# A change to a kernel

A Trainium2 kernel in raw Bass. Each change is traced through the code before it is run; then its result is given, and at the end why.

## The inputs

From the reference program:

~~~python
kernel_name = 'mk_audio_tower_d4_tok_audfeat512_r4_8f405a'
~~~

The reference program's inputs, by name, type and shape:

~~~text
x: float32 [64, 250, 24]
L0_tok_W: float32 [128, 120]
L0_tok_b: float32 [128]
L0_tok_gamma: float32 [128]
L0_tok_beta: float32 [128]
L0_attn_Lambda_re: float32 [128, 64]
L0_attn_Lambda_im: float32 [128, 64]
L0_attn_P: float32 [128, 64, 2]
L0_attn_B: float32 [128, 64, 2]
L0_attn_C: float32 [128, 64, 2]
L0_attn_D: float32 [128]
L0_attn_log_step: float32 [128]
L0_ffn_W_router: float32 [128, 32]
L0_ffn_b_router: float32 [32]
L0_ffn_W_up: float32 [8, 128, 341]
L0_ffn_b_up: float32 [8, 341]
L0_ffn_W_down: float32 [32, 341, 128]
L0_ffn_b_down: float32 [32, 128]
L1_attn_li_Win: float32 [128, 128]
L1_attn_li_Wrec: float32 [128, 128]
L1_attn_li_tau: float32 [128]
L1_attn_li_b: float32 [128]
L1_attn_li_Wout: float32 [128, 128]
L1_attn_re_Wq: float32 [128, 128]
L1_attn_re_Wk: float32 [128, 128]
L1_attn_re_Wv: float32 [128, 128]
L1_attn_re_Wo: float32 [128, 128]
L1_attn_re_bo: float32 [128]
L1_attn_re_theta: float32 [8]
L1_attn_re_gnw: float32 [128]
L1_attn_re_gnb: float32 [128]
L1_attn_la_Wq: float32 [128, 128]
L1_attn_la_bq: float32 [128]
L1_attn_la_Wk: float32 [128, 128]
L1_attn_la_bk: float32 [128]
L1_attn_la_Wv: float32 [128, 128]
L1_attn_la_bv: float32 [128]
L1_attn_la_Wo: float32 [128, 128]
L1_attn_la_bo: float32 [128]
L1_attn_rt_W1: float32 [32, 128]
L1_attn_rt_b1: float32 [32]
L1_attn_rt_W2: float32 [3, 32]
L1_attn_rt_b2: float32 [3]
L1_attn_fusion_w: float32 [3]
L1_attn_ln_w: float32 [128]
L1_attn_ln_b: float32 [128]
L1_ffn_gate_w: float32 [128, 16]
L1_ffn_w1: float32 [16, 128, 512]
L1_ffn_b1: float32 [16, 512]
L1_ffn_w2: float32 [16, 512, 128]
L1_ffn_b2: float32 [16, 128]
L1_ffn_sw1: float32 [128, 512]
L1_ffn_sb1: float32 [512]
L1_ffn_sw2: float32 [512, 128]
L1_ffn_sb2: float32 [128]
L2_attn_W_slow: float32 [2576, 128]
L2_attn_W_out: float32 [128, 512]
L2_attn_ln_gamma: float32 [128]
L2_attn_ln_beta: float32 [128]
L2_ffn_Wg: float32 [128, 8]
L2_ffn_W1: float32 [8, 128, 256]
L2_ffn_b1: float32 [8, 256]
L2_ffn_W2: float32 [8, 256, 128]
L2_ffn_b2: float32 [8, 128]
L3_attn_pos_emb: float32 [1, 511, 128]
L3_attn_Wq: float32 [128, 128]
L3_attn_bq: float32 [128]
L3_attn_Wk: float32 [128, 128]
L3_attn_bk: float32 [128]
L3_attn_Wv: float32 [128, 128]
L3_attn_bv: float32 [128]
L3_attn_Wp: float32 [128, 128]
L3_attn_bp: float32 [128]
L3_attn_Wo: float32 [128, 128]
L3_attn_bo: float32 [128]
L3_attn_pos_bias_u: float32 [8, 16]
L3_attn_pos_bias_v: float32 [8, 16]
L3_ffn_Wg: float32 [128, 16]
L3_ffn_bg: float32 [16]
L3_ffn_We: float32 [16, 128, 128]
L3_ffn_be: float32 [16, 128]
~~~

## The kernel

This version passes the check below. Parts that the changes do not touch are left out, as marked.

~~~python
import concourse.bass as bass
from concourse import mybir
from contextlib import ExitStack, contextmanager
F32 = mybir.dt.float32
BF16 = mybir.dt.bfloat16
I32 = mybir.dt.int32
U32 = mybir.dt.uint32
ALU = mybir.AluOpType
ACT = mybir.ActivationFunctionType
AX = mybir.AxisListType
B = 64
TIN = 250
# ... lines 13 to 41 left out
    def sb(self, name, shape, dt=F32):
        return self.ctx.enter_context(self.nc.sbuf_tensor(f"{self.name}_{name}", shape, dt))
    def ps(self, name, shape, dt=F32):
        return self.ctx.enter_context(self.nc.psum_tensor(f"{self.name}_{name}", shape, dt))
# ... lines 46 to 72 left out
def consts_stage(nc, st, ident):
    ready = st.sem("ident_ready")
    with st.step() as block:
        @block.gpsimd
        def _(pool):
            nc.gpsimd.memset(ident[:], 0.0).then_inc(ready, 1)
            pool.wait_ge(ready, 1)
            nc.gpsimd.affine_select(out=ident[:], in_=ident[:], compare_op=ALU.not_equal, fill=1.0,
                                    base=0, pattern=[[-1, 128]], channel_multiplier=1).then_inc(ready, 1)
            pool.wait_ge(ready, 2)
def tok_stage(nc, c, x, W, b, gamma, beta, H):
    K = CTX * DIN
    NG, NB = NT // CT, 3
    with Stage(nc, "tok") as st:
# ... lines 87 to 104 left out
        s_own = st.sem("own")
# ... lines 106 to 111 left out
        V = nc.vector
        with st.step() as block:
# ... lines 114 to 129 left out
            def _(pe):
                pe.wait_ge(s_w, 64)
                nc.tensor.transpose(tp[0][:, 0, :], wn[:], c.ident[:]).then_inc(s_tp, 1)
        frames = bass.AP(x.tensor, 0, [[TIN * DIN, B], [DIN, HT], [HT * DIN, 2], [1, K]])
        with st.step() as block:
# ... lines 135 to 143 left out
            def _(pe):
                def turn(i):
                    pe.wait_ge(s_in[i % NB], 32 * NBI * (i // NB + 1))
                    for g in range(2):
                        if i >= 2:
                            pe.wait_ge(s_cp, 2 * (i - 2) + g + 1)
                        for k in range(4):
                            ins = nc.tensor.transpose(tp[2 * (i % 2) + g][:, k, 0:HT], fr[i % NB][:, 4 * g + k, :], c.ident[0:HT, 0:HT])
# ... lines 152 to 222 left out
def ln_stage(nc, c, name, src, dst, dstT, second=None):
    NG, NB = NT // CT, 5
    with Stage(nc, name) as st:
# ... lines 226 to 237 left out
        s_own = st.sem("own")
# ... lines 239 to 247 left out
        V = nc.vector
# ... lines 249 to 261 left out
        with st.step() as block:
# ... lines 263 to 337 left out
            def _(act):
                def roots(q):
                    k = q % NB
                    act.wait_ge(s_mv[k], q // NB + 1)
                    nc.scalar.activation(rstd[k][:], mv[k][:, :, 1], ACT.Sqrt, bias=epsc[:, 0:1]).then_inc(s_sq, 1)
                def roots_z(q):
                    k = q % NB
                    act.wait_ge(s_vz, q + 1)
                    nc.scalar.activation(rstd[k][:], mv[k][:, :, 1], ACT.Sqrt, bias=epsc[:, 0:1]).then_inc(s_qz, 1)
# ... lines 347 to 359 left out
            def _(pe):
                for q in range(NG if dstT is not None else 0):
# ... lines 362 to 367 left out
                    for g in range(2):
                        if q >= 2:
                            pe.wait_ge(s_cp, 2 * (q - 2) + g + 1)
                        for k in range(4):
                            ins = nc.tensor.transpose(tp[2 * (q % 2) + g][:, k, 0:HT], y[:, 4 * g + k, :], c.ident[0:HT, 0:HT])
                        ins.then_inc(s_tp, 1)
SN = 64
# ... lines 375 to 388 left out
def s4_kernel_stage(nc, c, Lre, Lim, P, Bm, C, Dv, log_step, cos, sin, dre, dim, kpad):
    with Stage(nc, "s4k") as st:
# ... lines 391 to 407 left out
        S = st.sb("S", [HT, 2, 2, SN, 8])
# ... lines 409 to 412 left out
        s_own = st.sem("own")
        s_act = st.sem("act")
# ... lines 415 to 423 left out
        with st.step() as block:
# ... lines 425 to 440 left out
            def _(act):
                act.wait_ge(s_in, 16 * 15)
                nc.scalar.activation(ls[:], ls[:], ACT.Exp, scale=-1.0).then_inc(s_act, 1)
            @block.vector
            def _(dve):
# ... lines 446 to 451 left out
                dve.wait_ge(s_act, 1)
# ... lines 453 to 476 left out
            def _(pe):
                pe.wait_ge(s_q, 1)
                for k in range(11):
                    nc.tensor.transpose(tps[k // 4][:, k % 4, :], q[:, k, :, :].rearrange("p a n -> p (a n)"),
                                        c.ident[:]).then_inc(s_tp, 1)
        NI = SN // SC
        with st.step() as block:
# ... lines 484 to 504 left out
            def _(dve):
# ... lines 506 to 517 left out
                def sums(i):
                    for k in range(2):
                        dve.wait_ge(s_mm, 2 * i + k + 1)
                        V.tensor_copy(S[:, k, :, i * SC:i * SC + SC, :], sp_[k][:].rearrange("p i g q -> p g i q")).then_inc(s_sm, 1)
# ... lines 522 to 543 left out
        with st.step() as block:
            @block.vector
            def _(dve):
                own = Chain(dve, s_own)
                V = nc.vector
                s = lambda n: S[:, :, :, :, n].rearrange("p c g i -> p c (g i)")
# ... lines 550 to 590 left out
def s4_conv_stage(nc, c, kpad, H, h_out, xn, xnT):
    NG, NB = NT // CT, 3
    with Stage(nc, "s4c") as st:
# ... lines 594 to 604 left out
        s_own = st.sem("own")
# ... lines 606 to 612 left out
        V = nc.vector
# ... lines 614 to 627 left out
        with st.step() as block:
# ... lines 629 to 665 left out
            def _(act):
                def roots(q):
                    act.wait_ge(s_mv, q + 1)
                    nc.scalar.activation(rstd[q % 2][:], mv[q % 2][:, :, 1], ACT.Sqrt, bias=epsc[:, 0:1]).then_inc(s_sq, 1)
# ... lines 670 to 697 left out
    with Stage(nc, "lnf") as st:
# ... lines 699 to 707 left out
        s_own = st.sem("own")
# ... lines 709 to 714 left out
        V = nc.vector
        tiles = lambda t, q: t.rearrange("(j p) d -> p j d", p=HT)[:, CT * q:CT * q + CT, :]
        with st.step() as block:
# ... lines 718 to 757 left out
            def _(act):
                def roots(q):
                    act.wait_ge(s_mv, q + 1)
                    nc.scalar.activation(rstd[q % 2][:], mv[q % 2][:, :, 1], ACT.Sqrt, bias=epsc[:, 0:1]).then_inc(s_sq, 1)
# ... lines 762 to 772 left out
            def _(pe):
                for q in range(NG):
                    pe.wait_ge(s_x, q + 1)
                    for g in range(2):
                        if q >= 2:
                            pe.wait_ge(s_cp, 2 * (q - 2) + g + 1)
                        for k in range(4):
                            ins = nc.tensor.transpose(tp[2 * (q % 2) + g][:, k, 0:HT], xb[q % NB][:, 4 * g + k, :], c.ident[0:HT, 0:HT])
                        ins.then_inc(s_tp, 1)
class SharedBeside:
    F, NB = 512, 3
    FC = F // 128
    NG = NT // CT
# ... lines 786 to 790 left out
        FC, NB = self.FC, self.NB
# ... lines 792 to 811 left out
        NB = self.NB
# ... lines 813 to 824 left out
        NG, NB = self.NG, self.NB
# ... lines 826 to 835 left out
        nc, FC, NB, NG = self.nc, self.FC, self.NB, self.NG
# ... lines 837 to 860 left out
    def scalar(self, act):
        act.wait_ge(self.s_w, 64)
        for k in range(2 * self.NG):
            if k >= 2:
                act.wait_ge(self.s_dn, k - 1)
            for f in range(self.FC):
                act.wait_ge(self.s_up, k * self.FC + f + 1)
                self.nc.scalar.activation(self.a[k % 2][:, f, :], self.hp[f], ACT.Gelu_apprx_tanh, bias=self.bu[:, f:f + 1]).then_inc(self.s_a, 1)
# ... lines 869 to 883 left out
def route_stage(nc, c, name, E, cap, xnT, Wr, br, xp, idx_out, cum, ends, beside=None):
# ... lines 885 to 889 left out
    NB, NW = 4, 8
    EDGE = (slice(0, 112), slice(112, HT))
    with Stage(nc, name) as st:
# ... lines 893 to 899 left out
        bias = st.sb("bias", [HT, E])
# ... lines 901 to 903 left out
        before = st.sb("before", [128, 128])
# ... lines 905 to 926 left out
        s_own = st.sem("own")
# ... lines 928 to 949 left out
        V = nc.vector
        grp = lambda m: m[:].rearrange("p (e c) -> p e c", c=C)
        with st.step() as block:
            @block.sync
            def _(sp):
                sp.dma_start(wr[:], Wr[:, :]).then_inc(s_in, 16)
                if br is not None:
                    sp.dma_start(bias[:], wide(br, HT)).then_inc(s_in, 16)
# ... lines 958 to 982 left out
            def _(pe):
# ... lines 984 to 992 left out
                for i in range(TC):
# ... lines 994 to 996 left out
                    ins = nc.tensor.transpose(tp[i // 4 % 4][:, i % 4, 0:HT], L[:, i].rearrange("p e c -> p (e c)"), c.ident[0:HT, 0:HT])
# ... lines 998 to 1000 left out
            def _(dve):
                own = Chain(dve, s_own)
                own(V.memset(tau[:], 0.0))
                if br is None:
                    own(V.memset(bias[:], 0.0))
                else:
                    dve.wait_ge(s_in, 32)
                for q in range(NQ):
                    cc, i0 = divmod(CT * q, TC)
                    dve.wait_ge(s_lp, q + 1)
                    V.tensor_tensor(L[:, i0:i0 + CT, :, cc], lp[q % 2], bias[:, None, :].to_broadcast([HT, CT, E]), ALU.add).then_inc(s_l, 1)
# ... lines 1012 to 1121 left out
def experts_stage(nc, c, name, E, cap, F, share, fn, xp, idx_in, Wup, bup, Wdn, bdn, acc):
# ... lines 1123 to 1127 left out
    NG = G // 4
# ... lines 1129 to 1131 left out
    with Stage(nc, name) as st:
# ... lines 1133 to 1156 left out
        V = nc.vector
        with st.step() as block:
# ... lines 1159 to 1219 left out
            def _(act):
                for n in range(NJ):
# ... lines 1222 to 1226 left out
                    for f in range(FC):
                        m = n * FC + f
                        act.wait_ge(s_up, m + 1)
                        nc.scalar.activation(a[n % 2][0:fw[f], f, :], hp[m % 4][0:fw[f], :], fn, bias=bu[i % 2][0:fw[f], f:f + 1]).then_inc(s_a, 1)
            @block.tensor
            def _(pe):
                def turn(n):
                    pe.wait_ge(s_g[n % NX], 64 * (n // NX + 1))
                    if n >= 2:
                        pe.wait_ge(s_xT, n - 1)
                    for t in range(4):
                        ins = nc.tensor.transpose(tp[n % 2][:, t, 0:HT], xg[n % NX][:, t, 0:D], c.ident[0:HT, 0:HT])
                    ins.then_inc(s_tp, 1)
                def ups(n):
                    i = n // JOBS
                    if n % JOBS == 0:
                        pe.wait_ge(s_in[i % 2], LOADS * (i // 2 + 1))
                    pe.wait_ge(s_xT, n + 1)
                    for f in range(FC):
                        m = n * FC + f
                        if m >= 4:
                            pe.wait_ge(s_a, m - 3)
                        nc.tensor.matmul(hp[m % 4][0:fw[f], :], up[i % 2][:, f * 128:f * 128 + fw[f]], xT[n % 2][:],
                                         start=True, stop=True).then_inc(s_up, 1)
                def downs(n):
                    i, s = n // JOBS, n // NG % share
                    pe.wait_ge(s_a, (n + 1) * FC)
                    if n >= 2:
                        pe.wait_ge(s_y, n - 1)
                    for t in range(4):
                        o = yp[n % 2][:, t, :]
                        for f in range(FC):
                            nc.tensor.matmul(o, a[n % 2][0:fw[f], f, t * HT:(t + 1) * HT], dn[i % 2][0:fw[f], s, f, :], start=(f == 0), stop=False)
                        ins = nc.tensor.matmul(o, onerow[:], bd[i % 2][:, s, :], start=False, stop=True)
                    ins.then_inc(s_dn, 1)
                pe.wait_ge(s_one, 1)
                turn(0)
                for n in range(NJ):
                    ups(n)
                    if n + 1 < NJ:
                        turn(n + 1)
                    downs(n)
NH = 8
HD = D // NH
DT = 0.1
US = 6
def turn_weights_stage(nc, c, name, weights, dst):
    n = len(weights)
    with Stage(nc, name) as st:
        w = st.sb("w", [D, n, D])
        wt = st.sb("wt", [D, n, D])
        tp = [st.ps(f"tp{i}", [D, 4, D]) for i in range(2)]
        s_in = st.sem("loaded")
        s_tp = st.sem("transposed")
        s_cp = st.sem("copied")
        s_out = st.sem("stored")
        with st.step() as block:
            @block.sync
            def _(sp):
                for k, x in enumerate(weights):
                    sp.dma_start(w[:, k, :], x[:, :]).then_inc(s_in, 16)
                sp.wait_ge(s_cp, n)
                sp.dma_start(dst.rearrange("n p d -> p n d"), wt[:]).then_inc(s_out, 16)
                sp.wait_ge(s_out, 16)
            @block.tensor
            def _(pe):
                pe.wait_ge(s_in, 16 * n)
                for k in range(n):
                    if k >= 2:
                        pe.wait_ge(s_cp, k - 1)
                    nc.tensor.transpose(tp[k % 2][:, 0, :], w[:, k, :], c.ident[:]).then_inc(s_tp, 1)
            @block.vector
            def _(dve):
                for k in range(n):
                    dve.wait_ge(s_tp, k + 1)
                    nc.vector.tensor_copy(wt[:, k, :], tp[k % 2][:, 0, :]).then_inc(s_cp, 1)
def liquid_stage(nc, c, xnT, wt, li_tau, li_b, liqT):
    NG, NB = B // 2, 4
    with Stage(nc, "liquid") as st:
        S = st.sb("S", [D, B, T])
        x = [st.sb(f"x{i}", [D, 2 * T]) for i in range(NB)]
        ab = [st.sb(f"ab{i}", [D, 2, T]) for i in range(2)]
        at = st.sb("at", [D, 2, T])
        w = st.sb("w", [D, 3, D])
        cols = st.sb("cols", [D, 2])
        tau = st.sb("tau", [D, T])
        t1 = st.sb("t1", [D, T])
        a = [st.sb(f"a{i}", [D, B]) for i in range(2)]
# ... lines 1315 to 1320 stand in the diff
        s_pj = st.sem("projected")
        s_cp = st.sem("copied")
        s_ab = st.sem("absolute")
        s_ad = st.sem("absolute_added")
        s_t = st.sem("tau_args")
        s_sp = st.sem("softplus")
        s_mm = st.sem("multiplied")
        s_act = st.sem("act")
        s_p = st.sem("decayed_state")
        s_h = st.sem("state")
        s_out = st.sem("stored")
        V = nc.vector
        with st.step() as block:
            @block.sync
            def _(sp):
                sp.dma_start(w[:, 0:2, :], wt[0:2].rearrange("n p d -> p n d")).then_inc(s_w, 16)
                sp.dma_start(cols[:, 0:1], li_tau.rearrange("(p a) -> p a", a=1)).then_inc(s_w, 16)
                sp.dma_start(cols[:, 1:2], li_b.rearrange("(p a) -> p a", a=1)).then_inc(s_w, 16)
                for i in range(NG):
                    if i >= NB:
                        sp.wait_ge(s_pj, i - NB + 1)
                    sp.dma_start(x[i % NB][:], xnT[:, i * 2 * T:(i + 1) * 2 * T]).then_inc(s_in[i % NB], 16)
            @block.tensor
            def _(pe):
                pe.wait_ge(s_w, 48)
                for i in range(NG):
                    pe.wait_ge(s_in[i % NB], 16 * (i // NB + 1))
# ... lines 1348 to 1353 stand in the diff
                    act.wait_ge(s_cp, i + 1)
                    if i >= 2:
                        act.wait_ge(s_ad, i - 1)
                    nc.scalar.activation(ab[i % 2][:], S[:, 2 * i:2 * i + 2, :], ACT.Abs).then_inc(s_ab, 1)
                act.wait_ge(s_t, 1)
                nc.scalar.activation(t1[:], t1[:], ACT.Exp).then_inc(s_sp, 1)
                act.wait_ge(s_sp, 1)
                nc.scalar.activation(t1[:], t1[:], ACT.Ln, bias=1.0).then_inc(s_sp, 1)
            @block.vector
# ... lines 1363 to 1368 stand in the diff
                own(V.tensor_scalar(w[:, 2, :], w[:, 1, :], DT, None, ALU.mult))
                def absolute(i):
                    dve.wait_ge(s_ab, i + 1)
                    if i:
                        dve.wait_ge(s_ad, i)
                    V.tensor_tensor(at[:], at[:], ab[i % 2][:], ALU.add).then_inc(s_ad, 1)
                for i in range(NG):
                    dve.wait_ge(s_pj, i + 1)
                    V.tensor_copy(S[:, 2 * i:2 * i + 2, :], pp[i % NB][:, 0:2 * T].rearrange("p (b t) -> p b t", b=2)).then_inc(s_cp, 1)
                    if i:
                        absolute(i - 1)
                absolute(NG - 1)
                dve.wait_ge(s_ad, NG)
                own(V.tensor_tensor(tau[:], at[:, 0, :], at[:, 1, :], ALU.add))
                own(V.tensor_scalar(tau[:], tau[:], 0.1 / B, cols[:, 0:1], ALU.mult, ALU.add))
                own(V.tensor_scalar(t1[:], tau[:], -1.0, None, ALU.mult))
                V.tensor_tensor(t1[:], tau[:], t1[:], ALU.min).then_inc(s_t, 1)
                dve.wait_ge(s_sp, 2)
                own(V.scalar_tensor_tensor(tau[:], tau[:], 0.0, t1[:], ALU.max, ALU.add))
                own(V.reciprocal(tau[:], tau[:]))
                own(V.tensor_scalar(tau[:], tau[:], -DT, 1.0, ALU.mult, ALU.add))
        with st.step() as block:
# ... lines 1391 to 1400 stand in the diff
                    if t:
                        pe.wait_ge(s_act, t)
                    nc.tensor.matmul(o, w[:, 2, :], a[(t + 1) % 2][:], start=False, stop=True).then_inc(s_mm, 1)
            @block.scalar
            def _(act):
                for t in range(T):
# ... lines 1407 to 1413 stand in the diff
                    if t:
                        dve.wait_ge(s_h, t)
                        dve.wait_ge(s_mm, t)
                    before = hz[:] if t == 0 else S[:, :, t - 1]
                    V.tensor_scalar(p[t % 2][:], before, tau[:, t:t + 1], None, ALU.mult).then_inc(s_p, 1)
                    dve.wait_ge(s_p, t + 1)
                    dve.wait_ge(s_act, t + 1)
                    V.scalar_tensor_tensor(S[:, :, t], a[t % 2][:], DT, p[t % 2][:], ALU.mult, ALU.add).then_inc(s_h, 1)
            @block.sync
            def _(sp):
                lv = liqT.rearrange("p (b t) -> p b t", b=B)
                for k in range(3):
                    r = slice(82 * k, 82 * k + 82)
                    sp.wait_ge(s_h, 82 * k + 82)
                    sp.dma_start(lv[:, :, r], S[:, :, r]).then_inc(s_out, 16)
                sp.wait_ge(s_out, 16 * 3)
def mix_weights_stage(nc, c, xnT, W1, b1, W2, b2, fusion, wgt):
    R = D // 4
    with Stage(nc, "mixw") as st:
        x = st.sb("x", [D, B, T])
        m = st.sb("m", [D, B])
        w1 = st.sb("w1", [R, D])
        w2 = st.sb("w2", [3, R])
        w1T = st.sb("w1T", [D, R])
        w2T = st.sb("w2T", [R, 3])
        b1c = st.sb("b1c", [R, 1])
        r1 = st.sb("r1", [R, B])
        rows = st.sb("rows", [B, 2, 3])
        z = st.sb("z", [B, 2, 3])
        red = st.sb("red", [B, 2])
        p = [st.ps(f"p{i}", [128, 512]) for i in range(4)]
        s_in = st.sem("loaded")
        s_own = st.sem("own")
        s_mm = st.sem("multiplied")
        s_x = st.sem("ready")
        s_act = st.sem("act")
        s_out = st.sem("stored")
        V = nc.vector
        with st.step() as block:
            @block.sync
            def _(sp):
                sp.dma_start(w1[:], W1[:, :]).then_inc(s_in, 16)
                sp.dma_start(w2[:], W2[:, :]).then_inc(s_in, 16)
                sp.dma_start(b1c[:], b1.rearrange("(p a) -> p a", a=1)).then_inc(s_in, 16)
                sp.dma_start(rows[:, 0, :], wide(b2, B)).then_inc(s_in, 16)
                sp.dma_start(rows[:, 1, :], wide(fusion, B)).then_inc(s_in, 16)
                xv = xnT.rearrange("p (b t) -> p b t", b=B)
                for k in range(8):
                    sp.dma_start(x[:, 8 * k:8 * k + 8, :], xv[:, 8 * k:8 * k + 8, :]).then_inc(s_in, 16)
                sp.wait_ge(s_x, 6)
                sp.dma_start(wgt[:, :], z[:, 0, :]).then_inc(s_out, 16)
                sp.wait_ge(s_out, 16)
            @block.tensor
            def _(pe):
                pe.wait_ge(s_in, 16 * 13)
                nc.tensor.transpose(p[0][:, 0:R], w1[:], c.ident[0:R, 0:R]).then_inc(s_mm, 1)
                nc.tensor.transpose(p[1][0:R, 0:3], w2[:], c.ident[0:3, 0:3]).then_inc(s_mm, 1)
                pe.wait_ge(s_x, 3)
                nc.tensor.matmul(p[2][0:R, 0:B], w1T[:], m[:], start=True, stop=True).then_inc(s_mm, 1)
                pe.wait_ge(s_x, 4)
                nc.tensor.matmul(p[3][0:B, 0:3], r1[:], w2T[:], start=True, stop=True).then_inc(s_mm, 1)
            @block.vector
            def _(dve):
                own = Chain(dve, s_own)
                dve.wait_ge(s_in, 16 * 13)
                own(V.tensor_reduce(m[:], x[:], AX.X, ALU.add))
                V.tensor_scalar(m[:], m[:], 1.0 / T, None, ALU.mult).then_inc(s_x, 1)
                dve.wait_ge(s_mm, 2)
                V.tensor_copy(w1T[:], p[0][:, 0:R]).then_inc(s_x, 1)
                V.tensor_copy(w2T[:], p[1][0:R, 0:3]).then_inc(s_x, 1)
                dve.wait_ge(s_mm, 3)
                V.tensor_scalar(r1[:], p[2][0:R, 0:B], b1c[:, 0:1], 0.0, ALU.add, ALU.max).then_inc(s_x, 1)
                dve.wait_ge(s_mm, 4)
                own(V.tensor_tensor(z[:, 0, :], p[3][0:B, 0:3], rows[:, 0, :], ALU.add))
                own(V.tensor_copy(z[:, 1, :], rows[:, 1, :]))
                own(V.tensor_reduce(red[:], z[:], AX.X, ALU.max))
                V.tensor_tensor(z[:], z[:], red[:].unsqueeze(2).to_broadcast([B, 2, 3]), ALU.subtract).then_inc(s_x, 1)
                dve.wait_ge(s_act, 1)
                own(V.tensor_reduce(red[:], z[:], AX.X, ALU.add))
                own(V.reciprocal(red[:], red[:]))
# ... lines 1494 to 1496 left out
            def _(act):
                act.wait_ge(s_x, 5)
                nc.scalar.activation(z[:], z[:], ACT.Exp).then_inc(s_act, 1)
def head_masks(pool, nc, own, headmask, blockmask=None):
# ... lines 1501 to 1504 left out
        own(P.affine_select(out=v, in_=v, compare_op=ALU.is_ge, fill=0.0, base=0, pattern=[[-HD, NH], [0, wd]], channel_multiplier=1))
        own(P.affine_select(out=v, in_=v, compare_op=ALU.is_ge, fill=0.0, base=HD - 1, pattern=[[HD, NH], [0, wd]], channel_multiplier=-1))
PARTS = (slice(0, 112), slice(112, HT))
def retention_stage(nc, c, xnT, liqT, wt, vecs, theta, wgt, h, h_out):
# ... lines 1509 to 1511 left out
    with Stage(nc, "ret") as st:
# ... lines 1513 to 1517 left out
        cols = st.sb("cols", [D, 3])
# ... lines 1519 to 1566 left out
        s_own = st.sem("own")
# ... lines 1568 to 1586 left out
        V, P = nc.vector, nc.gpsimd
        tmp_ = lambda k: sc[k % 2][1][:, 0:2, :]
        with st.step() as block:
            @block.sync
            def _(sp):
# ... lines 1592 to 1596 left out
                for k, v in enumerate((lbq, gnw, gnb)):
                    sp.dma_start(cols[:, k:k + 1], v.rearrange("(p a) -> p a", a=1)).then_inc(s_w, 16)
# ... lines 1599 to 1616 left out
            def _(dve):
                own = Chain(dve, s_own)
                own(V.memset(eps[:], EPS))
                own(V.tensor_copy(one[:], c.ident[0:HT, 0:HT]))
# ... lines 1621 to 1627 left out
                V.tensor_copy(gbw[:], cols[:, 2:3].to_broadcast([D, HT])).then_inc(s_dd, 1)
# ... lines 1629 to 1631 left out
                own(V.tensor_tensor(cen[:], c.ident[:], bmean[:], ALU.subtract))
# ... lines 1633 to 1643 left out
                own(V.tensor_scalar(w[:, RO, :], w[:, RO, :], cols[:, 1:2], None, ALU.mult))
# ... lines 1645 to 1653 left out
        for j in range(G + 2):
            front, mid, late = j < G, 1 <= j <= G, j >= 2
            order += [("S", j, 0), ("S", j, 1)] * front + [("W", j - 2)] * late
            order += [("T", j - 1, q) for q in range(3)] * mid + [("K", j), ("S", j, 2), ("S", j, 3), ("N", j)] * front
# ... lines 1658 to 1664 left out
        with nc.Fori(0, B // G) as i, st.step() as block:
# ... lines 1666 to 1681 left out
            def _(pe):
# ... lines 1683 to 1707 left out
                def scores(j, q):
                    f, rp = divmod(q, 2)
                    p = free("S", j, q)
# ... lines 1711 to 1732 left out
                def turn(j, q):
                    p = free("T", j, q)
                    pe.wait_ge(s_ex, 2 * j + (1 if q == 0 else 2))
                    for b in range(2):
                        for a in range(4):
# ... lines 1738 to 1741 left out
                            ins = nc.tensor.transpose(p[0:HT, b, a * 128:a * 128 + HT], src, c.ident[0:HT, 0:HT])
# ... lines 1743 to 1755 left out
                def centre(j):
                    p = free("C", j)
                    if j < G:
                        pe.wait_ge(s_dd, dve_upto("N", j))
                        for f in range(2):
                            ins = nc.tensor.transpose(p[:, 1, f * HT:(f + 1) * HT], lin[:, f, :], c.ident[0:HT, 0:HT])
# ... lines 1762 to 1806 left out
            def _(dve):
# ... lines 1808 to 1829 left out
                def scored(j, q):
                    f, rp = divmod(q, 2)
                    wd = HT * (f + 1)
                    dve.wait_ge(s_g, at["S", j, q] + 1)
                    sv = sc[j % 2][f][:, 4 * rp:4 * rp + 4, :].rearrange("p (b a) s -> p b a s", a=2)
                    V.tensor_tensor(sv, slot("S", j, q)[0:HT, :, 0:2 * wd].rearrange("p b (a s) -> p b a s", a=2),
                                    dm[:, f, None, None, 0:wd].to_broadcast([HT, 2, 2, wd]), ALU.mult).then_inc(s_dd, 1)
                    if rp:
                        dve.wait_ge(s_dd, dve_upto("S", j, q))
# ... lines 1839 to 1931 left out
            def _(act):
                def exped(j, f):
                    act.wait_ge(s_mx, 2 * j + f + 1)
                    for hd in range(NH):
                        sv = sc[j % 2][f][:, hd, :]
                        ins = nc.scalar.activation(sv, sv, ACT.Exp, bias=mx[j % 2][:, f, hd:hd + 1])
                    ins.then_inc(s_ex, 1)
                def elu_parts(j):
# ... lines 1940 to 1943 left out
                    nc.scalar.activation(Eq[:], p[:, 0, 0:T], ACT.Exp, bias=cols[:, 0:1])
                    nc.scalar.activation(Rq[:], p[:, 0, 0:T], ACT.Relu, bias=cols[:, 0:1]).then_inc(s_da, 1)
# ... lines 1946 to 1971 left out
                def roots(j):
# ... lines 1973 to 1975 left out
                    if j >= 3:
# ... lines 1977 to 1979 left out
                        nc.scalar.activation(sd[:], mv[(j - 3) % 2][:, :, 1], ACT.Sqrt, bias=eps[:, 0:1]).then_inc(s_ls, 1)
# ... lines 1981 to 2002 left out
def slow_weights_stage(nc, c, W, dst, Wout, dst_out):
    NR = 5 * KW // 128
    with Stage(nc, "slow") as st:
# ... lines 2006 to 2016 left out
        with st.step() as block:
# ... lines 2018 to 2034 left out
            def _(pe):
                pe.wait_ge(s_in, 16 * (2 * NR + FH + 1))
                for n in range(NR + 5):
                    if n >= 2:
                        pe.wait_ge(s_cp, n - 1)
                    if n < NR:
                        ins = nc.tensor.transpose(tp[n % 2][:, 0, :], w[:, n, :], c.ident[:])
                    elif n == NR:
                        ins = nc.tensor.transpose(tp[n % 2][:, 0, 0:2 * FH], w[0:2 * FH, n, :], c.ident[0:2 * FH, 0:2 * FH])
                    else:
                        ins = nc.tensor.transpose(tp[n % 2][:, 0, :], wo[:, n - NR - 1, :], c.ident[:])
# ... lines 2046 to 2057 left out
def delta_stage(nc, c, xT, wslow, kr, ur, zz):
    with Stage(nc, "delta") as st:
# ... lines 2060 to 2084 left out
        s_own = st.sem("own")
# ... lines 2086 to 2104 left out
        V = nc.vector
# ... lines 2106 to 2130 left out
        def step_of(base, solves, preps):
            work = entries(solves) if solves else [(0, n, None) for n in range(28)]
            with st.step() as block:
                @block.tensor
                def _(pe):
# ... lines 2136 to 2184 left out
                    for p, n, job in work:
# ... lines 2186 to 2201 left out
                        if n in TURN_AT:
# ... lines 2203 to 2206 left out
                            for m in range(4):
                                ins = nc.tensor.transpose(gp[(NG_ * p + 5 + j) % 2][:, m * 128:(m + 1) * 128],
                                                          QK[:, j, m * 128:(m + 1) * 128], c.ident[:])
# ... lines 2210 to 2419 left out
def recur_stage(nc, c, kr, ur, zz, hs):
# ... lines 2421 to 2425 left out
    PB, NB, NMK = 8, 4, 16
    with Stage(nc, "recur") as st:
# ... lines 2428 to 2436 left out
        E = [st.sb(f"E{a}", [128, 8 * EW]) for a in range(2)]
# ... lines 2438 to 2467 left out
        V = nc.vector
# ... lines 2469 to 2486 left out
        with st.step() as block:
# ... lines 2488 to 2499 left out
            def _(dve):
# ... lines 2501 to 2503 left out
                V.tensor_reduce(par8[:], c.ident[:].rearrange("p (s k) -> p k s", k=8), AX.X, ALU.add).then_inc(s_own[0], 1)
                V.tensor_reduce(par16[:], c.ident[:].rearrange("p (s k) -> p k s", k=16), AX.X, ALU.add).then_inc(s_own[0], 1)
                dve.wait_ge(s_own[0], len(zeros) + 2)
                V.tensor_reduce(side[:], par16[:].rearrange("p (w k) -> p w k", w=2), AX.X, ALU.add).then_inc(s_own[0], 1)
                for h in range(2):
                    V.tensor_copy(Ih[:, h, h::2], c.ident[:, h::2]).then_inc(s_own[0], 1)
                dve.wait_ge(s_own[0], len(zeros) + 5)
        def run(i, half, following):
            with st.step() as block:
# ... lines 2513 to 2583 left out
                def _(act):
# ... lines 2585 to 2595 left out
                    def exped(a, t):
                        cp = 2 * GROUPS[a][1]
                        act.wait_ge(s_mx[a], t + 1)
                        nc.scalar.activation(e[a][0:cp], Hh[a][0:cp, t, :], ACT.Exp, bias=mx[a][0:cp, 0:1],
# ... lines 2600 to 2631 left out
                def _(pe):
                    def turn(a, t):
                        n = t % SC + 1
                        pe.wait_ge(s_dot[a], t + 1)
                        nc.tensor.transpose(wT[a][0:8 * n, 0:128], w[a][:, 0:n, :].rearrange("p s k -> p (s k)"), c.ident[:]).then_inc(s_tr[a], 1)
# ... lines 2637 to 2756 left out
def delta_out_stage(nc, c, hs, wout, xn, h, h_out):
    NG, NB = B // 2, 6
    EDGE = (slice(0, 112), slice(112, HT))
    with Stage(nc, "dout") as st:
# ... lines 2761 to 2783 left out
        with st.step() as block:
# ... lines 2785 to 2806 left out
            def _(pe):
                def turn(n):
# ... lines 2809 to 2813 left out
                    for m in range(4):
                        ins = nc.tensor.transpose(tp[j][:, m, 0:HT], t[g % NB][:, j, m * 128:(m + 1) * 128], c.ident[0:HT, 0:HT])
# ... lines 2816 to 2854 left out
def choice_stage(nc, c, xn, xnT, Wg, W1, b1, W2, b2, h, h_out):
    NQ, NB = NT // CT, 4
    NP, NL = B // 2, 3
    EDGE = (slice(0, 112), slice(112, HT))
    with Stage(nc, "choice") as st:
# ... lines 2860 to 2894 left out
        s_own = st.sem("own")
# ... lines 2896 to 2916 left out
        V = nc.vector
        with st.step() as block:
# ... lines 2919 to 2938 left out
            def _(pe):
# ... lines 2940 to 2949 left out
                for m in range(2 * RG):
                    r, cc = divmod(m, 2)
                    nc.tensor.transpose(tp[m // 4][:, m % 4, 0:HT], L[:, cc, 16 * r:16 * r + 16, :].rearrange("p b e -> p (b e)"),
                                        c.ident[0:HT, 0:HT]).then_inc(s_tt, 1)
                pe.wait_ge(s_ps, 1)
                for m in range(2 * RG):
                    r, cc = divmod(m, 2)
                    nc.tensor.transpose(tp[m // 4][0:HT, m % 4, :], PT[:, r, cc * HT:(cc + 1) * HT], c.ident[:]).then_inc(s_tb, 1)
# ... lines 2958 to 3014 left out
        with st.step() as block:
# ... lines 3016 to 3034 left out
            def _(pe):
# ... lines 3036 to 3045 left out
                def turn(i, k, cc):
# ... lines 3047 to 3050 left out
                    for m in range(4):
                        ins = nc.tensor.transpose(tp[cc][:, m, 0:HT], PG[i % 2][:, k, cc, 2 * m:2 * m + 2, :].rearrange("p e s -> p (e s)"),
                                                  c.ident[0:HT, 0:HT])
# ... lines 3054 to 3143 left out
            def _(act):
# ... lines 3145 to 3152 left out
                for i in range(NP):
                    if i:
                        act.wait_ge(s_dn, 2 * i)
                    for e in range(CE):
                        act.wait_ge(s_up, CE * i + e + 1)
                        for f in range(2):
                            nc.scalar.activation(a[:, e, f].rearrange("p b s -> p (b s)"), up[e % 2][:, f].rearrange("p b s -> p (b s)"),
                                                 ACT.Gelu, bias=bu[:, e, f:f + 1]).then_inc(s_a, 1)
# ... lines 3161 to 3164 left out
def position_stage(nc, c, pos, Wp, bp, pT):
    with Stage(nc, "pos") as st:
# ... lines 3167 to 3177 left out
        with st.step() as block:
# ... lines 3179 to 3187 left out
            def _(pe):
                pe.wait_ge(s_in, 48)
                for k in range(4):
                    ins = nc.tensor.transpose(tp[:, k, 0:HT], e[:, k, :], c.ident[0:HT, 0:HT])
# ... lines 3192 to 3201 left out
def relative_stage(nc, c, xnT, pT, Wq, bq, Wk, bk, Wv, bv, Wo, bo, pu, pv_, scr, h, h_out):
# ... lines 3203 to 3206 left out
    with Stage(nc, "rel") as st:
        w = st.sb("w", [D, 4, D])
        cols = st.sb("cols", [D, 5])
# ... lines 3210 to 3230 left out
        s_own = st.sem("own")
# ... lines 3232 to 3240 left out
        s_ad = st.sem("scores_added")
# ... lines 3242 to 3245 left out
        V = nc.vector
        with st.step() as block:
            @block.sync
            def _(sp):
                for k, m in enumerate((Wq, Wk, Wv, Wo)):
                    sp.dma_start(w[:, k, :], m[:, :]).then_inc(s_w, 16)
                for k, v in enumerate((bq, bk)):
                    sp.dma_start(cols[:, k:k + 1], v.rearrange("(p a) -> p a", a=1)).then_inc(s_w, 16)
                for k, v in enumerate((pu, pv_)):
                    sp.dma_start(cols[:, 2 + k:3 + k], bass.AP(v.tensor, 0, [[1, D], [1, 1]])).then_inc(s_w, 16)
                sp.dma_start(cols[:, 4:5], bv.rearrange("(p a) -> p a", a=1)).then_inc(s_w, 16)
# ... lines 3257 to 3268 left out
            def _(dve):
# ... lines 3270 to 3276 left out
                own(V.tensor_tensor(cols[:, 2:3], cols[:, 2:3], cols[:, 0:1], ALU.add))
                own(V.tensor_tensor(cols[:, 3:4], cols[:, 3:4], cols[:, 0:1], ALU.add))
                V.tensor_copy(bvw[:], cols[:, 4:5].to_broadcast([D, HT])).then_inc(s_dd, 1)
# ... lines 3280 to 3283 left out
        def step_of(new, cur):
# ... lines 3285 to 3288 left out
            for j in range(G + 2):
                for q in range(4):
                    if j < G:
                        order += [("S", j, q)] * CU + [("B", j, 2 * q), ("B", j, 2 * q + 1)] * NX
# ... lines 3293 to 3303 left out
            with st.step() as block:
# ... lines 3305 to 3340 left out
                def _(pe):
# ... lines 3342 to 3367 left out
                    def scores(j, q):
                        f, rp = divmod(q, 2)
                        p = free("S", j, q)
# ... lines 3371 to 3386 left out
                    def turn(j, q):
# ... lines 3388 to 3390 left out
                        for sh in range(2):
                            for a in range(4):
                                ins = nc.tensor.transpose(p[0:HT, sh, a * 128:a * 128 + HT],
                                                          sc[j % NR][:, f, 4 * rp + a, sh * HT:(sh + 1) * HT], c.ident[0:HT, 0:HT])
# ... lines 3395 to 3437 left out
                def _(dve):
                    own = Chain(dve, s_own)
                    full = [D, 2, T]
                    def masked(dst, p, b):
                        return V.scalar_tensor_tensor(dst[:], p[:, 0, None, 0:T].to_broadcast(full), cols[:, b:b + 1],
                                                      hp[:].unsqueeze(2).to_broadcast(full), ALU.add, ALU.mult)
                    def projected(j):
# ... lines 3445 to 3447 left out
                        if CU:
                            dve.wait_ge(s_g, at["C", j] + 1)
                            masked(QU, slot("C", j), 2)
                            V.tensor_scalar(KT[:], slot("C", j)[:, 1, 0:T], cols[:, 1:2], None, ALU.add).then_inc(s_dd, 1)
                            dve.wait_ge(s_g, at["V", j] + 1)
                            four = [HT, 2, 2, D]
                            V.tensor_tensor(Vp[j % 3][:], slot("V", j)[0:HT, 0, 0:2 * D].rearrange("p (f d) -> p f d", f=2).unsqueeze(2).to_broadcast(four),
                                            mk[:, None, :, :].to_broadcast(four), ALU.mult).then_inc(s_dd, 1)
                    def scored(j, q):
                        f, rp = divmod(q, 2)
                        hs_ = slice(4 * rp, 4 * rp + 4)
                        dve.wait_ge(s_g, at["S", j, q] + 1)
                        dve.wait_ge(s_bd[j % NR][f], 32 * (j // NR + 1))
                        sv = sc[j % NR][:, f, hs_, :].rearrange("p (b a) s -> p b (a s)", a=2)
                        V.tensor_tensor(sv, sv, slot("S", j, q)[0:HT, :, 0:2 * T], ALU.add).then_inc(s_dd, 1)
                        dve.wait_ge(s_dd, dve_upto("S", j, q))
# ... lines 3464 to 3500 left out
                def _(act):
                    def exped(j, q):
                        f, rp = divmod(q, 2)
                        act.wait_ge(s_mx, 4 * j + q + 1)
                        if f:
                            for hd in range(4 * rp, 4 * rp + 4):
                                sv = sc[j % NR][:, f, hd, :]
                                ins = nc.scalar.activation(sv, sv, ACT.Exp, bias=mx[j % 2][:, f, hd:hd + 1], scale=SCALE)
# ... lines 3509 to 3537 left out
def last_stage(nc, c, Wg, bg, We, be, h, out):
    E = 16
    NG = NT // CT
    NB = 4
    WARM = 6
    EDGE = (slice(0, 112), slice(112, HT))
    with Stage(nc, "last") as st:
# ... lines 3545 to 3565 left out
        keep = st.sb("keep", [128, 512], BF16)
# ... lines 3567 to 3571 left out
        s_own = st.sem("own")
# ... lines 3573 to 3580 left out
        s_act = st.sem("exp_done")
# ... lines 3582 to 3586 left out
        V = nc.vector
        tiles = lambda t, q: t.rearrange("(j p) d -> p j d", p=HT)[:, CT * q:CT * q + CT, :]
        with st.step() as block:
# ... lines 3590 to 3600 left out
            def _(pool):
# ... lines 3602 to 3605 left out
                own(P.memset(keep[:], 0.0))
            @block.tensor
            def _(pe):
                for q in range(NG):
                    pe.wait_ge(s_x, q + 1)
                    for g in range(2):
                        if q >= 2:
                            pe.wait_ge(s_cp, 2 * (q - 2) + g + 1)
                        for k in range(4):
                            ins = nc.tensor.transpose(tp[2 * (q % 2) + g][:, k, 0:HT], xb[q % 2][:, 4 * g + k, :], c.ident[0:HT, 0:HT])
# ... lines 3616 to 3620 left out
                for k in range(2):
                    nc.tensor.matmul(p[1][:, k * B:(k + 1) * B], wide2[:, k, :], c.ident[0:B, 0:B], start=True, stop=True)
                nc.tensor.transpose(p[2][0:E, 0:B], hot[:], c.ident[0:B, 0:B]).then_inc(s_mm, 1)
            @block.scalar
            def _(act):
                def roots(q):
                    act.wait_ge(s_mv, q + 1)
                    nc.scalar.activation(rstd[q % 2][:], mv[q % 2][:, :, 1], ACT.Sqrt, bias=epsc[:, 0:1]).then_inc(s_sq, 1)
# ... lines 3629 to 3640 left out
                nc.scalar.activation(z[:], z[:], ACT.Exp).then_inc(s_act, 1)
            @block.vector
            def _(dve):
# ... lines 3644 to 3679 left out
                dve.wait_ge(s_act, 1)
# ... lines 3681 to 3697 left out
        with st.step() as block:
# ... lines 3699 to 3720 left out
            def _(pe):
                for b in range(B):
# ... lines 3723 to 3732 left out
                    if b < WARM:
                        for _ in range(3):
                            nc.tensor.matmul(tp[b % 4][:].rearrange("p a t -> p (a t)"), keep[:, 0:128], keep[:], start=True, stop=True)
# ... lines 3736 to 3742 left out
def build_audio_tower(nc, a, out):
# ... lines 3744 to 3755 left out
    with Stage(nc, "const") as st:
        class c:
            ident = st.sb("ident", [128, 128])
        consts_stage(nc, st, c.ident)
# ... lines 3760 to 3818 left out
~~~

## The check

Each version is built for the chip and then run in the instruction-level simulator with its race detector on. The run must end, and the outputs must be finite and agree with the reference within bounds. A version can fail by a data race, a semaphore race, a deadlock, NaN or inf, wrong values, a read of memory that it has not written, or a refusal by the build. The simulator fills memory that was never written with NaN and refuses most reads of bytes that still belong to an earlier tile. The race detector takes semaphore waits and drains, with what follows from them, as order. Queue order serves between TensorE's matmuls and transposes, except in the row-tile case below; on another engine it does not order a compute instruction's write after an earlier compute instruction's read, whatever the distance. It also counts as data races, when nothing orders them, two engines on one PSUM bank and 32-partition quadrant, reads included; two matmuls from different row tiles of one tiling mode into one bank and quadrant; and two Pool instructions in which different Q7 cores both read or both write the same 16 partitions, the cores being counted from each operand's start partition. A wait on an engine's compute instruction covers its earlier compute instructions. Most reads of SBUF or PSUM bytes last written under another tensor's name are refused, padding included.

## Change 1, to the kernel above

~~~diff
--- before.py
+++ after.py
@@ -1315,6 +1315,8 @@
         p = [st.sb(f"p{i}", [D, B]) for i in range(2)]
         hz = st.sb("hz", [D, B])
         pp = [st.ps(f"pp{i}", [D, 512]) for i in range(NB)]
+        keep = st.sb("keep", [128, 512], BF16)
+        spare = st.ps("spare", [128, 512])
         s_w = st.sem("weights")
         s_in = [st.sem(f"loaded{i}") for i in range(NB)]
         s_own = st.sem("own")
@@ -1348,6 +1350,9 @@
                     if i >= NB:
                         pe.wait_ge(s_cp, i - NB + 1)
                     nc.tensor.matmul(pp[i % NB][:, 0:2 * T], w[:, 0, :], x[i % NB][:], start=True, stop=True).then_inc(s_pj, 1)
+                pe.wait_ge(s_ad, NG)
+                for _ in range(24):
+                    nc.tensor.matmul(spare[:], keep[:, 0:128], keep[:], start=True, stop=True)
             @block.scalar
             def _(act):
                 for i in range(NG):
@@ -1363,6 +1368,7 @@
             def _(dve):
                 own = Chain(dve, s_own)
                 own(V.memset(at[:], 0.0))
+                own(V.memset(keep[:], 0.0))
                 for z in (a[1], p[1], hz):
                     own(V.memset(z[:], 0.0))
                 dve.wait_ge(s_w, 48)
@@ -1391,10 +1397,14 @@
             @block.tensor
             def _(pe):
                 for t in range(T):
-                    o = pp[t % 2][:, 0:B]
-                    if t >= 2:
-                        pe.wait_ge(s_act, t - 1)
-                    nc.tensor.matmul(o, c.ident[:], S[:, :, t], start=True, stop=False)
+                    o = pp[t // 2 % NB][:, t % 2 * B:t % 2 * B + B]
+                    if t % 2 == 0:
+                        if t >= 2 * NB:
+                            pe.wait_ge(s_act, t - 2 * NB + 2)
+                        nc.tensor.matmul(pp[t // 2 % NB][:, 0:2 * B].rearrange("p (s b) -> p s b", s=2), c.ident[:], S[:, :, t:t + 2].rearrange("p b s -> p s b"),
+                                         start=True, stop=False)
+                    for _ in range(1 + t % 2):
+                        nc.tensor.matmul(spare[:], keep[:, 0:128], keep[:], start=True, stop=True)
                     if t:
                         pe.wait_ge(s_p, t)
                     nc.tensor.matmul(o, w[:, 1, :], p[(t + 1) % 2][:], start=False, stop=False)
@@ -1407,7 +1417,7 @@
                     act.wait_ge(s_mm, t + 1)
                     if t >= 2:
                         act.wait_ge(s_h, t - 1)
-                    nc.scalar.activation(a[t % 2][:], pp[t % 2][:, 0:B], ACT.Tanh, bias=cols[:, 1:2]).then_inc(s_act, 1)
+                    nc.scalar.activation(a[t % 2][:], pp[t // 2 % NB][:, t % 2 * B:t % 2 * B + B], ACT.Tanh, bias=cols[:, 1:2]).then_inc(s_act, 1)
             @block.vector
             def _(dve):
                 for t in range(T):
~~~

### Trace

1. The diff, hunk by hunk.
- Hunk 1: adds SBUF `keep` [128, 512] BF16 and PSUM `spare` [128, 512] fp32 to `liquid_stage`.
- Hunk 2: in the first step, TensorE gains `pe.wait_ge(s_ad, NG)` and 24 matmuls that read `keep` and write `spare`.
- Hunk 3: VectorE gains `own(V.memset(keep[:], 0.0))`.
- Hunk 4: in the second step, `o` moves from `pp[t % 2][:, 0:B]` to `pp[t // 2 % NB][:, t % 2 * B:t % 2 * B + B]`. The identity matmul runs on even t only, covers 2·B columns and reads `S[:, :, t:t + 2]`. The wait `s_act >= t - 1` gives way to `s_act >= t - 2 * NB + 2` on even t ≥ 8. One or two `spare` matmuls are added per trip.
- Hunk 5: the Tanh reads the new `pp` slice.

2. Constants. B = 64, NB = 4, NG = 32. The store loop covers 3 × 82 = 246 time steps and waits for `s_h >= 246`, which points to T = 246. The definition of T is left out. An even T keeps `S[:, :, t:t + 2]` in range at the last even trip, t = 244.

3. Space. PSUM holds four `pp` tensors of 512 fp32, 2 KiB each per partition, plus `spare` at 2 KiB: 5 of 8 banks. `keep` adds 1 KiB of SBUF per partition, a small growth, so no sum is formed. By size each `pp[i]` fills one whole bank, so both column halves of one `pp` tensor share a bank.

4. Operands. The `spare` matmul has a bf16 stationary [128, 128], a bf16 moving [128, 512] and an fp32 output of 512 columns, which is one bank. The paired identity matmul writes 128 contiguous columns viewed as [p, 2, 64]. Its moving view has free steps of 1 element (s) and 246 elements (b), both inside a partition row of `S`. Column s·64 + b receives `S[:, b, t + s]`, which matches the slice `t % 2 * B`. The dtypes stay fp32 on both inputs, so the operands are legal.

5. Is `keep` written before TensorE reads it? VectorE's memset comes first in its stream, well before the adds that end in `.then_inc(s_ad, 1)`. TensorE waits `s_ad >= 32`, reached by `absolute(NG - 1)`. A wait on an engine's compute instruction covers its earlier compute instructions, so the memset is ordered before the first read. `s_ad` is raised by VectorE alone, 32 times, so the wait can be met and has one source. `spare` is written by TensorE only, always with `start=True`, and nobody reads it. Queue order serves between those matmuls.

6. Accumulation. The Trainium skill, page "PSUM — Partial Sum Buffer", states that a first matmul clears the written-bits of the bank that holds its output and of no other, and that later matmuls add where the bit is set. At t = 0 the `start=True` matmul sets bits on columns 0:128 of `pp[0]`. The `spare` matmuls clear another bank. The two `start=False` matmuls of t = 0 add on 0:64, those of t = 1 add on 64:128. No second start falls in `pp[0]` until t = 8. The sums come out as in the passing code.

7. Reads of `S`. VectorE overwrites `S[:, :, t]` after `dve.wait_ge(s_act, t + 1)`. The Tanh of trip t follows `s_mm >= t + 1`, which covers TensorE's earlier matmuls. At even t the matmul reads columns t and t + 1 before `s_mm` reaches t + 1, so both overwrites come later. Column t + 1 still holds the projected input, since its overwrite needs `s_act >= t + 2`. VectorE's write of column t − 1 touches other bytes. This suspicion closes.

8. Bank reuse. At t = 8, `pp[0]` is started again after `s_act >= 2`, the Tanh of t = 1, the last reader of that bank. At t = 120 the bank is 60 % 4 = 0 and the wait is `s_act >= 114`, the Tanh of t = 113, with 113 // 2 % 4 = 0. At t = 244 the bank is 122 % 4 = 2 and the wait is 238, the Tanh of t = 237, bank 118 % 4 = 2. The new wait is exact on all three trips.

9. Two trips in one bank. Trip 0: TensorE ends with `.then_inc(s_mm, 1)`. ScalarE passes `act.wait_ge(s_mm, 1)` and reads `pp[0][:, 0:64]` on all D partitions. Trip 1: TensorE skips the even branch, issues two `spare` matmuls, waits `pe.wait_ge(s_p, t)` with t = 1, and issues `matmul(o, w[:, 1, :], p[0][:], start=False, stop=False)` with `o = pp[0][:, 64:128]`. The wait `pe.wait_ge(s_act, t)` stands only after it, before the `w[:, 2, :]` matmul.

10. Does `s_p >= 1` imply that the Tanh of t = 0 has finished? On VectorE at t = 0 the `if t:` waits are skipped and `tensor_scalar(p[0][:], hz, ...)` raises `s_p` to 1 before `dve.wait_ge(s_act, t + 1)`. So it does not. TensorE's write to `pp[0]` columns 64:128 and ScalarE's read of columns 0:64 have no wait between them in either direction.

11. A middle trip, t = 121, bank 0. TensorE waits `s_p >= 121`, raised in VectorE's trip 120 after `s_h >= 120` and `s_mm >= 120`. `s_h >= 120` follows `s_act >= 120`, the Tanh of t = 119 only. The Tanh of t = 120 reads `pp[0][:, 0:64]` unordered with the write to `pp[0][:, 64:128]`. The last trip, t = 245, has the same gap in bank 2 against the Tanh of t = 244. In the passing code these two accesses fell in `pp[0]` and `pp[1]`, separate banks.

12. Do disjoint columns save it? The same PSUM page states that two engines collide on one bank and quadrant even at different addresses, and the check counts such a pair as a data race. The two `spare` matmuls delay TensorE but are neither waits nor drains, so they give no order.

13. Remaining places. For odd t − 1 to even t the banks differ, so no conflict arises there. The removed wait `s_act >= t - 1` guarded only bank reuse, handled in step 8. No wait added depends on TensorE work that comes after it, so no cycle forms. How steps are separated is in left-out lines.

14. Weighing. The build, the initial writes, the accumulation and the counts close. One fault stands: on every odd trip, first at t = 1, TensorE writes the `pp` bank that ScalarE reads for trip t − 1, with no ordering on any schedule. The forecast is a PSUM bank conflict reported as a data race on `pp[0]`.

Verdict before the run: it fails with a data race (chance of passing: 5 in 100).

### Result

The version failed with a data race.

~~~text
PsumBankConflict: PSUM bank conflict (core 0): Activation READ(liquid_pp0) and the earlier PE WRITE(liquid_pp0) both use PSUM bank 0, partitions 0-31, and nothing orders them: the earlier instruction is PE instruction #2267 and engine Activation is only synchronized with PE instructions through #2264.
Prior Instruction I-10279 :  PE Matmult wait:S[liquid_decayed_state]>=1 out=[dt.float32@liquid_pp0_set+64:[[512, 128], [1, 64]]] in=[dt.float32@liquid_p0_set:[[64, 128], [1, 64]], dt.float32@liquid_w_set+128:[[384, 128], [1, 128]]] start_tensor_calc=False stop_tensor_calc=False tile_size=(128, 128) tile_position=(0, 0) 
Current Instruction I-11868 : ACT Activation wait:S[liquid_multiplied]>=1 out=[dt.float32@liquid_a0_set:[[64, 128], [1, 64]]] in=[dt.float32@liquid_pp0_set:[[512, 128], [1, 64]], dt.float32@liquid_cols_set+1:[[2, 128], [1, 1]], 1, 0] func=ActivationFunctionType.Tanh  update:S[liquid_act]++1
~~~

## Trying a fix

Steps 9 and 10 found this: PE's I-10279, after liquid_decayed_state >= 1, writes liquid_pp0 from 64; I-11868 is the Tanh of t = 0. On odd trips PE must wait for the preceding Tanh before its first write, since one matmul cannot spread the pair over two banks.

~~~diff
--- before.py
+++ after.py
@@ -1408,4 +1408,6 @@
                     if t:
                         pe.wait_ge(s_p, t)
+                    if t % 2:
+                        pe.wait_ge(s_act, t)
                     nc.tensor.matmul(o, w[:, 1, :], p[(t + 1) % 2][:], start=False, stop=False)
                     if t:
~~~

On odd t, s_act >= t covers the Tanh of t - 1, which needs s_mm >= t from the previous trip and, from t = 3 on, s_h >= t - 2 from an earlier one, so no cycle forms. Even trips use another bank, already guarded on reuse. No count or space changes. The paired matmul and spare writes remain; what is left is a hidden refusal of interleaved accumulation in one bank, which the written-bits do not suggest. Chance of passing: 91 in 100.

The patched version stopped with an error in the simulator.

~~~text
RuntimeError: I-10280: start=False matmul into liquid_pp0 outside an open accumulation group in that PSUM bank (none started, already stopped, or the data belongs to another group): missing start=True?
~~~

### A second try, on top of the first

The run shows that the first patch fell short: the conflict is no longer reported, and a second fault that it hid shows. The pair opens one group in liquid_pp0 with start=True at t = 0. Trip 0's w[:, 2, :] matmul then closes it with stop=True. Trip 1 sends start=False matmuls to columns 64:128 of that bank; I-10280 is likely its w[:, 1, :] matmul, moved up one by the added wait. A start=True there would overwrite the identity term. Stopping only on odd trips would make the even Tanh read an open group. Both faults come from the line that pairs consecutive trips in one bank. The repair gives each trip its own start in bank t % NB, keeping the four-bank rotation and the spare matmuls.

~~~diff
--- before.py
+++ after.py
@@ -1398,16 +1398,12 @@
             def _(pe):
                 for t in range(T):
-                    o = pp[t // 2 % NB][:, t % 2 * B:t % 2 * B + B]
-                    if t % 2 == 0:
-                        if t >= 2 * NB:
-                            pe.wait_ge(s_act, t - 2 * NB + 2)
-                        nc.tensor.matmul(pp[t // 2 % NB][:, 0:2 * B].rearrange("p (s b) -> p s b", s=2), c.ident[:], S[:, :, t:t + 2].rearrange("p b s -> p s b"),
-                                         start=True, stop=False)
+                    o = pp[t % NB][:, 0:B]
+                    if t >= NB:
+                        pe.wait_ge(s_act, t - NB + 1)
+                    nc.tensor.matmul(o, c.ident[:], S[:, :, t], start=True, stop=False)
                     for _ in range(1 + t % 2):
                         nc.tensor.matmul(spare[:], keep[:, 0:128], keep[:], start=True, stop=True)
                     if t:
                         pe.wait_ge(s_p, t)
-                    if t % 2:
-                        pe.wait_ge(s_act, t)
                     nc.tensor.matmul(o, w[:, 1, :], p[(t + 1) % 2][:], start=False, stop=False)
                     if t:
@@ -1420,5 +1416,5 @@
                     if t >= 2:
                         act.wait_ge(s_h, t - 1)
-                    nc.scalar.activation(a[t % 2][:], pp[t // 2 % NB][:, t % 2 * B:t % 2 * B + B], ACT.Tanh, bias=cols[:, 1:2]).then_inc(s_act, 1)
+                    nc.scalar.activation(a[t % 2][:], pp[t % NB][:, 0:B], ACT.Tanh, bias=cols[:, 1:2]).then_inc(s_act, 1)
             @block.vector
             def _(dve):
~~~

Each group now starts and stops inside one trip. The wait s_act >= t - NB + 1 covers the Tanh of t - NB, the bank's last reader, and consecutive trips use different banks, so the added wait can go. S[:, :, t] is still read before its overwrite, which needs s_act >= t + 1. Spare starts touch another bank. Space is unchanged; the remaining risk lies in left-out lines. Chance of passing: 95 in 100.

The patched version passed the check.

The run confirms that the patched version builds, ends and agrees with the reference; it was not run on a chip. The patch cures both faults: consecutive trips fall in different banks, and each trip has its own start and stop. It gives up the paired identity matmul and keeps the four-bank rotation and the `spare` matmuls. That I-10280 is the `w[:, 1, :]` matmul stayed a likely reading.

## Why change 1 failed

The rule that decides the first fault comes from the message and from the Trainium skill, page "PSUM — Partial Sum Buffer": two engines must be kept apart per bank and 32-partition quadrant, even on disjoint columns. Before the change `pp[t % 2]` put the write of the next trip in the other bank.

The second fault has another rule, shown by the first try's run: the simulator takes this kernel's `start=False` matmuls only while an accumulation group is open in their bank. Before the change every trip opened its group with the identity matmul and closed it with the `w[:, 2, :]` matmul.

A chip would be harmed by the first fault whenever the two accesses overlap in time: that page reports a collision error and wrong read data. The second is a rule of the check; on trn2 the same page has the stop flag without observable effect, and the set bits would let the matmuls of the odd trip add. So the first try's wait already removed the reported fault that a chip could meet; giving up the paired matmul answers the check's rule.

The trace in hindsight. The forecast was right. Steps 9 and 10 decided it; step 12 supplied the rule. One false phrase: step 5 says the `keep` memset "comes first in its stream", but it is second, after `own(V.memset(at[:], 0.0))`. The ordering through `s_ad >= 32` still holds. Steps 6 and 14 took the accumulation as closed from the written-bits alone. The first try's run refuted that for the check: the `stop=True` of the even trip ends the group before the odd trip adds to the bank. The counts of steps 8 and 11 recompute correctly. Step 2 inferred T = 246 from the store loop, and steps 4, 8 and 11 lean on it; step 13 left step separation to left-out lines. The failing version's result shows that the build accepted the new operands. The sums of the paired identity matmul were never run to a comparison, since the patched version does without it.

To carry over. When a change packs consecutive loop trips into column halves of one PSUM bank, check that the first TensorE write of the next trip is ordered, by a wait or by what follows from one, after the other engine's read of the previous trip, and that, with `start=False` matmuls issued as in this kernel, no `stop=True` closes the bank's group before the next trip's, unless that trip first opens its own group with `start=True`. Disjoint columns and filler matmuls give no order.
